# A change to a kernel

A Trainium2 kernel in raw Bass for eight cores. Each change is traced through the code before it is run; then its result is given, and at the end why.

## The inputs

From the reference program:

~~~python
kernel_name = 'mk_adaln_d1_jaxref_1024_bcaef6'
def setup_inputs(seed: int = 0):
    np.random.seed(seed)
    _w = jnp.asarray
    def _L0_attn_setup():
        import jax, jax.numpy as jnp
        import numpy as np
        B, S, H = (8, 1024, 1024)
        HEADS = 8
        HD = H // HEADS
        LAMBDA_INIT = 0.8
        LN_EPS = 1e-05
        key = jax.random.key(seed)
        ks = jax.random.split(key, 16)
        xavier = float(np.sqrt(6.0 / (H + H)))
        inp = {'hidden_states': jax.random.normal(ks[0], (B, S, H), dtype=jnp.float32), 'Wq': jax.random.uniform(ks[1], (H, H), jnp.float32, -xavier, xavier), 'bq': jnp.zeros((H,), jnp.float32), 'Wk': jax.random.uniform(ks[2], (H, H), jnp.float32, -xavier, xavier), 'bk': jnp.zeros((H,), jnp.float32), 'Wv': jax.random.uniform(ks[3], (H, H), jnp.float32, -xavier, xavier), 'bv': jnp.zeros((H,), jnp.float32), 'Wo': jax.random.uniform(ks[4], (H, H), jnp.float32, -xavier, xavier), 'bo': jnp.zeros((H,), jnp.float32), 'lambda_q1': 0.02 * jax.random.normal(ks[5], (HD,), jnp.float32), 'lambda_k1': 0.02 * jax.random.normal(ks[6], (HD,), jnp.float32), 'lambda_q2': 0.02 * jax.random.normal(ks[7], (HD,), jnp.float32), 'lambda_k2': 0.02 * jax.random.normal(ks[8], (HD,), jnp.float32), 'ln_w': jnp.ones((H,), jnp.float32), 'ln_b': jnp.zeros((H,), jnp.float32)}
        return inp
    _L0_attn_in = _L0_attn_setup()
    def _L0_ffn_setup():
        import jax, jax.numpy as jnp
        import numpy as np
        N_EMBD = 1024
        N_STATE = 4096
        key = jax.random.key(seed)
        k_x, k_w1, k_b1, k_w2, k_b2 = jax.random.split(key, 5)
        x = jax.random.normal(k_x, (4, 2048, N_EMBD), dtype=jnp.float32)
        w1 = jax.random.normal(k_w1, (N_EMBD, N_STATE), dtype=jnp.float32) * (1.0 / np.sqrt(N_EMBD))
        b1 = jax.random.normal(k_b1, (N_STATE,), dtype=jnp.float32) * 0.02
        w2 = jax.random.normal(k_w2, (N_STATE, N_EMBD), dtype=jnp.float32) * (1.0 / np.sqrt(N_STATE))
        b2 = jax.random.normal(k_b2, (N_EMBD,), dtype=jnp.float32) * 0.02
        return {'x': x, 'w1': w1, 'b1': b1, 'w2': w2, 'b2': b2}
    _L0_ffn_in = _L0_ffn_setup()
    _L0_c = _w((lambda *s: np.random.randn(*s).astype(np.float32) * 0.05)(8, 1024))
    _L0_wmod = _w((lambda *s: np.random.randn(*s).astype(np.float32) * 0.05)(1024, 6 * 1024) * (1024 ** -0.5))
    _d = {
        "L0_attn_hidden_states": _L0_attn_in["hidden_states"],
        "L0_attn_Wq": _L0_attn_in["Wq"],
        "L0_attn_bq": _L0_attn_in["bq"],
        "L0_attn_Wk": _L0_attn_in["Wk"],
        "L0_attn_bk": _L0_attn_in["bk"],
        "L0_attn_Wv": _L0_attn_in["Wv"],
        "L0_attn_bv": _L0_attn_in["bv"],
        "L0_attn_Wo": _L0_attn_in["Wo"],
        "L0_attn_bo": _L0_attn_in["bo"],
        "L0_attn_lambda_q1": _L0_attn_in["lambda_q1"],
        "L0_attn_lambda_k1": _L0_attn_in["lambda_k1"],
        "L0_attn_lambda_q2": _L0_attn_in["lambda_q2"],
        "L0_attn_lambda_k2": _L0_attn_in["lambda_k2"],
        "L0_attn_ln_w": _L0_attn_in["ln_w"],
        "L0_attn_ln_b": _L0_attn_in["ln_b"],
        "L0_ffn_w1": _L0_ffn_in["w1"],
        "L0_ffn_b1": _L0_ffn_in["b1"],
        "L0_ffn_w2": _L0_ffn_in["w2"],
        "L0_ffn_b2": _L0_ffn_in["b2"],
        "L0_c": _L0_c,
        "L0_wmod": _L0_wmod,
    }
    _x0 = _d["L0_attn_hidden_states"]
    _d["L0_attn_hidden_states"] = jax.random.normal(jax.random.fold_in(jax.random.key(seed), 1), (8, 4096, 1024), dtype=_x0.dtype)
    del _x0
    return _d
~~~

## The kernel

This version passes the check below. Parts that the changes do not touch are left out, as marked.

~~~python
import itertools
import numpy as np
from contextlib import ExitStack
import concourse.bass as bass
import concourse.mybir as mybir
from concourse.bass_utils import run_bass_kernel_spmd
F32 = mybir.dt.float32
BF16 = mybir.dt.bfloat16
AF = mybir.ActivationFunctionType
ALU = mybir.AluOpType
AXX = mybir.AxisListType.X
B, S, H, HEADS, HD, FF = 8, 4096, 1024, 8, 128, 4096
NT = S // 128
KT = H // 128
MT = FF // 128
CW = 512
NC = S // CW
QCW = 1024
NQC = S // QCW
NSEG = HEADS * NQC
NG = NSEG * NT
EPS = 1e-5
ISQ = float(1.0 / np.sqrt(HD))
LAMBDA_INIT = 0.8
OUT_SCALE = 1.0 - LAMBDA_INIT
NEG_HALF_LN_HD = float(-0.5 * np.log(HD))
R0 = 16512
RV = R0 + 65536
RW = RV + 33024
SL = [RW + 32768, RW + 49152, RW + 65536]
EX = SL[2] + 16384
AO = EX + 6144
SQ = AO + 4096
STG = SQ + 2048
CN = STG + 16384
C_C, C_BQ, C_BK, C_LNW, C_LNB, C_B1, C_L = 0, 8, 16, 24, 32, 40, 72
ORDER = [(h, qc) for h in range(6) for qc in range(NQC)]
ORDER += [(h, qc) for qc in range(NQC) for h in (6, 7)]
AVJ = [(0, 0), (0, 129), (0, 258), (1, 0), (1, 129), (1, 258), (2, 0), (2, 129)]
TB = (2, 3, 0, 1)
LAG = 4
class Waits:
    def __init__(self, engine):
        self.engine = engine
        self.passed = {}
    def wait_ge(self, sem, value):
        if self.passed.get(sem.name, 0) < value:
            self.engine.wait_ge(sem, value)
            self.passed[sem.name] = value
def use(atoms, after, before=()):
    return list(before), list(atoms), list(after)
def proj_use(h, c, w, after):
    return use([[("proj", h, c, w, kt)] for kt in range(KT)], [("proj_out", h, c, w)] + after)
def proj_uses(h, between):
    for c in range(NC):
        yield proj_use(h, c, 0, [] if c else [("square", h, c, 0)])
        if c:
            yield use([[("norm", h, c - 1)]], [("norm_out", h, c - 1), ("square", h, c, 0)])
        yield proj_use(h, c, 1, [("square", h, c, 1)])
        yield from between.get(c, ())
    yield use([[("norm", h, NC - 1)]], [("norm_out", h, NC - 1), ("bound_a", h)])
def bound_uses(h):
    yield use([[("bound_b", h)]], [], [])
def mod2_use(j):
    load = [("mod2_load", j + 1)] if j < 7 else []
    if j < 4:
        atoms = [[("mod2", j, i, k4 + k) for k in range(4)] for i in range(4) for k4 in (0, 4)]
        return use(atoms, load + [("mod2_out", j)])
    return use([[("mod2", j, 0, kt)] for kt in range(KT)], load + [("mod2_out", j)])
def head_uses(h):
    between = {1: [mod2_use(2 * h)], 5: [mod2_use(2 * h + 1)]} if h < 4 else {}
    if h >= 1:
        between[0] = bound_uses(h + 1)
    yield from proj_uses(h + 2, between)
def fold_uses():
    for ch in range(2):
        for i in range(2):
            yield use([[("wo_fold", ch, i, kt)] for kt in range(KT)],
                      [("wo_fold_out", ch, i, n) for n in range(KT if i else 1)])
def tile_uses(t):
    def more(n, *steps):
        return list(steps) if t + n < NT else []
    def back(n, *steps):
        return list(steps) if t >= n else []
    yield use([[("wo", t, 0, kt)] for kt in range(KT)],
              [("wo_out", t, 0)] + more(1, ("xg", t + 1))
              + back(1, ("norm2", t - 1), ("h2_store", t - 1)) + more(2, ("x_load", t + 2)))
    yield use([[("wo", t, 1, kt)] for kt in range(KT)],
              [("wo_out", t, 1)] + more(2, ("ao_load", t + 2)) + [("x1_store", t)]
              + more(1, ("ao_stats", t + 1)) + [("x1_stats", t)])
FOLD_IT = 24 * NT + 14
TILE_IT = 26 * NT + 13
AT = {0: [("mod2_load", 0)], 24 * NT: [("wo_load",)],
      26 * NT + 2: [("ao_load", 0), ("ao_load", 1), ("x_load", 0), ("x_load", 1), ("xg", 0)],
      TILE_IT - 2: [("ao_stats", 0)],
      30 * NT + 8: [("h2_load", 0)], 30 * NT + 20: [("h2_mod", 0)]}
for _n in range(16):
    AT[4 * NT + 16 + 34 * _n] = AT.get(4 * NT + 16 + 34 * _n, []) + [("cast", _n)]
for _n in range(8):
    AT[24 * NT + 40 + 8 * _n] = AT.get(24 * NT + 40 + 8 * _n, []) + [("w1_load", _n)]
class Filler:
    def __init__(self, steps):
        self.steps, self.todo = steps, []
        self.atoms = self.after = None
        self.pause, self.credit, self.end = 0, 0.0, 0
    def give(self, uses, end):
        self.todo += uses
        self.end = end
    def left(self):
        return sum(len(a) for _, a, _ in self.todo) + len(self.atoms or ())
    def begin(self):
        before, self.atoms, self.after = self.todo.pop(0)
        self.atoms = list(self.atoms)
        self.steps.extend(before)
    def atom(self):
        self.steps.extend(self.atoms.pop(0))
        if not self.atoms:
            self.steps.extend(self.after)
            self.atoms = None
            self.pause = 2
    def half(self, half, keep=False, least=0):
        if self.pause:
            self.pause -= 1
            return
        if self.atoms is None:
            if not self.todo or keep and len(self.todo[0][1]) == 1:
                return
        room = max(1.0, self.end - half - 2.0 * len(self.todo))
        self.credit = min(2.0, self.credit + self.left() / room)
        n = max(least, int(self.credit))
        for _ in range(n):
            if self.atoms is None:
                if self.pause or not self.todo:
                    break
                self.begin()
            if keep and len(self.atoms) == 1:
                break
            self.credit -= 1.0
            self.atom()
    def rest(self):
        while self.todo or self.atoms:
            if self.atoms is None:
                self.begin()
            self.atom()
        self.pause = 0
def stages():
    steps = []
    fill = Filler(steps)
    tiles = list(range(NT))
    for g in range(NG + 2):
        pos = g % NT
        steps.extend(AT.get(g, ()))
        if g < 24 * NT and g % (NQC * NT) == 0:
            fill.give(head_uses(g // (NQC * NT)), 2 * (g + NQC * NT) - 8)
        elif g == 24 * NT:
            fill.give(bound_uses(7), 2 * FOLD_IT)
        elif g == FOLD_IT:
            fill.give(fold_uses(), 2 * TILE_IT - 8)
        elif g >= TILE_IT and (g - TILE_IT) % 8 == 0 and g < NG - 8:
            fill.give(tile_uses(tiles.pop(0)), 2 * g + 16)
        border = pos < 4 and g >= 4
        if g < NG:
            steps.append(("qk", g))
            fill.half(2 * g, border and pos >= 1, 2 if border and pos == 2 else 0)
        if g == NG:
            steps.append(("avp", g - 2))
        elif g < NG and pos in (1, 3) and g > 1:
            steps.append(("avp", g - 3))
        elif g < NG and pos >= 4:
            steps.append(("av", g - 2))
        if g < NG:
            fill.half(2 * g + 1, border and pos in (1, 2), 1 if border and pos in (0, 2) else 0)
    fill.rest()
    steps.append(("att_end",))
    steps += [("w2_load", 0), ("w2_load", 1)]
    mt = 0
    for t in tiles:
        for _, atoms, after in tile_uses(t):
            for a in atoms:
                steps.extend(a)
            steps.extend(after)
            steps.append(("up", 0, mt))
            mt += 1
    steps += [("w2_load", 2), ("norm2", NT - 1), ("h2_store", NT - 1), ("w2_load", 3)]
    steps += [("up", 0, n) for n in range(mt, MT)]
    return steps
USE_OF = {"proj": 4, "norm": 3, "bound_b": 2, "mod2": 2, "wo_fold": 3, "wo": 3}
def bank_uses(steps):
    uses, last = {}, {}
# ... lines 190 to 196 left out
        key = s[:USE_OF[s[0]]]
        if key in uses:
            continue
        bank = next(cycle)
        by = "A" if s[0] == "bound_b" else "D"
        n_by[by] += 1
        uses[key] = (len(uses), bank, by, n_by[by], last.get(bank))
        last[bank] = key
    return uses, n_by
def build_nc():
    nc = bass.Bass("TRN2", target_bir_lowering=False)
    def din(name, shape):
        return nc.dram_tensor(name, shape, F32, kind="ExternalInput").ap()
# ... lines 210 to 218 left out
    out_d = nc.dram_tensor("out", [S, H], F32, kind="ExternalOutput").ap()
    ao_scr = nc.dram_tensor("ao_scr", [S, H], BF16, kind="Internal").ap()
    x1_scr = nc.dram_tensor("x1_scr", [S, H], F32, kind="Internal").ap()
    g_scr = nc.dram_tensor("g_scr", [2, H], F32, kind="Internal").ap()
    h2_scr = nc.dram_tensor("h2_scr", [S, H], BF16, kind="Internal").ap()
    w1b = nc.dram_tensor("w1b", [H, FF], BF16, kind="Internal").ap()
    w2b = nc.dram_tensor("w2b", [FF, H], BF16, kind="Internal").ap()
    root = ExitStack()
    def at(name, n, dt, off, parts=128):
        return nc.alloc_sbuf_tensor_at(name, [parts, n], dt, offset=off)
# ... lines 229 to 255 left out
    silu_r = at("silu_r", KT * 128, BF16, STG + 8192)
    tg = [at("tg%d" % i, 512, F32, STG + 10240 + 2048 * i) for i in range(2)]
    ln_r = [at("ln_r%d" % i, KT * 128, BF16, STG + 8192 + 2048 * i) for i in range(2)]
    ga_b = at("ga_b", H, F32, STG)
    gabo = at("gabo", H, F32, STG + 4096)
    xo = [at("xo%d" % i, H, F32, RW + 16384 + 4096 * i) for i in range(3)]
    tmp = [at("tmp%d" % i, 512, F32, RW + 28672 + 2048 * i) for i in range(2)]
    aoR = [at("aoR%d" % i, H, BF16, SL[2] + 2048 * i) for i in range(2)]
    aoT = [at("aoT%d" % i, H, BF16, SL[2] + 4096 + 2048 * i) for i in range(2)]
    h2 = [at("h2_%d" % i, H, BF16, STG + 8192 + 2048 * i) for i in range(3)]
    h2F = [at("h2F%d" % i, KT * CW, BF16, o) for i, o in enumerate((SL[2] + 8192, EX))]
    x1f = [at("x1f%d" % i, H, F32, o) for i, o in enumerate(
        (SL[2], SL[2] + 4096, STG + 8192, STG + 12288))]
    gb_b = at("gb_b", H, F32, STG)
    gbb2 = at("gbb2", H, F32, STG + 4096)
    yt = [at("yt%d" % i, 512, F32, EX + 8192 + 2048 * i) for i in range(2)]
    cn_off = [CN]
    def const(name, n, dt):
        size = -(-n * (2 if dt == BF16 else 4) // 32) * 32
        t = at(name, n, dt, cn_off[0])
        cn_off[0] += size
        return t
# ... lines 278 to 280 left out
    vecT = const("vecT", 76, F32)
# ... lines 282 to 298 left out
    rsB = [const("rsB%d" % i, 1, F32) for i in range(4)]
# ... lines 300 to 302 left out
    sc = [root.enter_context(nc.psum_tensor("sc%d" % i, [128, 1024], F32)) for i in range(2)]
    bk = [root.enter_context(nc.psum_tensor("bk%d" % i, [128, 512], F32)) for i in range(4)]
    def bank(i):
        if i < 4:
            return sc[i // 2][:, (i % 2) * 512:(i % 2 + 1) * 512]
        return bk[i - 4][:, :]
    def bank_bf(i):
        return bank(i).bitcast(BF16)
    def sem(name):
        return root.enter_context(nc.semaphore(name))
# ... lines 313 to 317 left out
    d_wms = sem("d_wms")
    d_g = [sem("d_g%d" % i) for i in range(2)]
    d_ao = [sem("d_ao%d" % i) for i in range(2)]
    d_ar = [sem("d_ar%d" % i) for i in range(2)]
    d_xo = [sem("d_xo%d" % i) for i in range(3)]
    d_xs = [sem("d_xs%d" % i) for i in range(3)]
    d_at = [sem("d_at%d" % i) for i in range(2)]
    d_h2 = [sem("d_h2_%d" % i) for i in range(3)]
    d_c = [sem("d_cast%d" % i) for i in range(2)]
    d_w1 = [sem("d_w1_%d" % i) for i in range(8)]
    d_w2 = [sem("d_w2_%d" % i) for i in range(4)]
    d_hf = [sem("d_hf%d" % i) for i in range(2)]
    d_xf = [sem("d_xf%d" % i) for i in range(4)]
# ... lines 331 to 341 left out
        sem(n) for n in ("p_sc", "a_exp", "p_av01", "p_av", "v_rec", "v_av"))
    p_use, v_use, a_use = sem("p_use"), sem("v_use"), sem("a_use")
    v_sq, v_silu, v_tg, v_gate, v_lnr, v_gab, v_ga = (
        sem(n) for n in ("v_sq", "v_silu", "v_tg", "v_gate", "v_lnr", "v_gab", "v_ga"))
    v_aos, v_mB, g_rB = sem("v_aos"), sem("v_mB"), sem("g_rB")
    v_x1s, v_mC, g_rC, g_rt = sem("v_x1s"), sem("v_mC"), sem("g_rC"), sem("g_rt")
    g_xg, g_x1, v_x1, v_h2 = (sem(n) for n in ("g_xg", "g_x1", "v_x1", "v_h2"))
    v_hm, g_gbb, g_xb, p_u, a_u, p_y, v_y, v_f = (
        sem(n) for n in ("v_hm", "g_gbb", "g_xb", "p_u", "a_u", "p_y", "v_y", "v_f"))
    steps = stages()
    uses, n_by = bank_uses(steps)
    use_sem = {"D": v_use, "A": a_use}
    def done_pe(key):
        return uses[key][0] + 1
    def emptied(key):
        return use_sem[uses[key][2]], uses[key][3]
    last_proj = ("proj", 7, NC - 1, 1)
    def wait_x1(e, t):
        e.wait_ge(g_x1, t + 1)
        e.wait_ge(v_x1, t + 1)
    def wait_hT(e, c):
        e.wait_ge(v_hT, c + 1)
        e.wait_ge(a_hT, 3 * c + 3)
    def wait_h(e, t):
        c, i = t // 4, t % 4
        if i < 2:
            e.wait_ge(v_h, 2 * c + i + 1)
        else:
            e.wait_ge(a_h, 2 * c + i - 1)
    def wait_kq(e, h, what, c):
        if h < 2:
            e.wait_ge(a_qk1, 4 * c + 2 * h + what + 1)
        else:
            s, n = emptied(("proj", h, c, what))
            e.wait_ge(s, n)
    def wait_use(e, key):
        e.wait_ge(p_use, done_pe(key))
    def wait_bank(e, key):
        before = uses[key][4]
        b = uses[key][1]
        if before is not None:
            s, n = emptied(before)
            e.wait_ge(s, n)
        elif b == 7:
            e.wait_ge(v_start, 4)
            e.wait_ge(v_nm1, 2 * NC)
            e.wait_ge(a_b4, 2)
        else:
            e.wait_ge(a_exp, NG)
# ... lines 391 to 394 left out
    def seg_of(g):
        return ORDER[g // NT]
    def av_out(m, b):
        n = 3 if b < 2 else 2
        return n, bk[b][:, 0:129 * n].rearrange("p (j c) -> p j c", c=129)
    def tensor_program(tensor):
        pe = Waits(tensor)
        def mm(out, lhsT, rhs, start, stop):
            return tensor.matmul(out, lhsT, rhs, start=start, stop=stop, skip_group_check=True)
        pe.wait_ge(d_vec, 160)
        pe.wait_ge(s_ident, 1)
        mm(bank(7)[:, 0:76], rows[:, :], ident_f[0:76, 0:76], True, True).then_inc(p_start, 1)
        pe.wait_ge(v_start, 2)
        pe.wait_ge(s_const, 2)
        mm(bank(7)[:, 80:82], p2m7[:, :], lam4[:, 0:2], True, True).then_inc(p_start, 1)
        pe.wait_ge(a_start, 1)
        for j in range(16):
# ... lines 412 to 434 left out
        def norms(c):
            for h in range(2):
                for w in range(2):
                    n = 4 * c + 2 * h + w
                    pe.wait_ge(g_sq1, n + 1)
                    if c:
                        pe.wait_ge(v_nm1, 2 * (c - 1) + h + 1)
                    else:
                        pe.wait_ge(v_start, 6)
                    mm(bank(6 + h)[64 * w:64 * w + 64, :], ones64[:, :], sqA[2 * h + w][:, :],
                       True, True).then_inc(p_nm1, 1)
        def qk_first(c, h):
            for w in range(2):
                n = 4 * c + 2 * h + w
                b = 4 + w
                if n >= 2:
                    pe.wait_ge(a_qk1, n - 1)
                pe.wait_ge(d_wa, 32)
                wait_hT(pe, c)
                for kt in range(KT):
                    i = mm(bank(b), W01[w][:, kt * 256 + h * 128:kt * 256 + (h + 1) * 128],
                           hT[:, kt * S + c * CW:kt * S + (c + 1) * CW], kt == 0, kt == KT - 1)
                i.then_inc(p_qk1, 1)
# ... lines 458 to 492 left out
        def av_bank(g, b):
            h, qc = seg_of(g)
            kt = g % NT
            for j in range(3 * b, min(3 * b + 3, 8)):
                off = AVJ[j][1]
                i = mm(bk[b][:, off:off + 129], expT[g % 4][:, j * 128:(j + 1) * 128],
                       v_aug[:, kt * 516 + (h % 4) * 129:kt * 516 + (h % 4 + 1) * 129],
                       kt == 0 and off == 0, kt == NT - 1)
            if b == 2:
                i.then_inc(p_av, 1)
            elif kt == NT - 1:
                i.then_inc(p_av01, 1)
# ... lines 505 to 530 left out
        for step in steps:
# ... lines 532 to 586 left out
            elif kind == "bound_b":
                h = step[1]
                wait_bank(pe, step)
                pe.wait_ge(a_b2, h + 1)
                mm(bank(7)[:, 0:1], p2m7[:, :], bnd[h % 2][:, 2:3], True, True).then_inc(p_use, 1)
            elif kind == "mod2":
                _, j, i, kt = step
# ... lines 594 to 606 left out
                if end:
                    ins.then_inc(p_use, 1)
            elif kind == "wo_fold":
                _, ch, i, kt = step
# ... lines 611 to 617 left out
                if kt == KT - 1:
                    ins.then_inc(p_use, 1)
            elif kind == "wo":
                _, t, ch, kt = step
                key = step[:3]
                b = uses[key][1]
                if kt == 0:
                    wait_bank(pe, key)
                    pe.wait_ge(d_at[t % 2], 16 * (t // 2 + 1))
                    s, n = emptied(("wo_fold", 1, 1))
                    pe.wait_ge(s, n)
                i = mm(bank(b), aoT[t % 2][:, kt * 128:(kt + 1) * 128],
                       Wo_sb[:, kt * H + ch * 512:kt * H + (ch + 1) * 512], kt == 0, kt == KT - 1)
                if kt == KT - 1:
                    i.then_inc(p_use, 1)
            elif kind == "up":
                up(step[1], step[2])
        pe.wait_ge(v_use, n_by["D"])
        pe.wait_ge(v_av, 3 * NSEG)
        for b in range(NC):
# ... lines 638 to 641 left out
    def scalar_program(scalar):
        sa = Waits(scalar)
        def act(out, in_, fn, bias=0.0, scale=1.0):
            return scalar.activation(out, in_, fn, bias=bias, scale=scale)
        scalar.dma_start(bvbc[:, :], bv_d[:].partition_broadcast(128)).then_inc(d_bv, 16)
        sa.wait_ge(v_start, 1)
        act(silu_T[:, :], vecT[:, C_C:C_C + 8], AF.Silu).then_inc(a_start, 1)
        sa.wait_ge(p_start, 2)
        act(lam4[:, 2:4], bank(7)[:, 80:82], AF.Exp, scale=128.0).then_inc(a_start, 1)
        def rstd(c):
            mvv = mvA[c % 2][:, :].rearrange("p (i s) -> p i s", s=2)
            sa.wait_ge(v_mv, 4 * c + 4)
            sa.wait_ge(s_const, 2)
            act(rsA[c % 2][:, :], mvv[:, :, 1], AF.Ln, bias=eps_c[:, 0:1]).then_inc(a_ln, 1)
            sa.wait_ge(a_ln, c + 1)
            act(rsA[c % 2][:, :], rsA[c % 2][:, :], AF.Exp, scale=-0.5).then_inc(a_rs, 1)
        def norm(c):
            sa.wait_ge(g_nm, 2 * c + 2)
            if c:
                sa.wait_ge(p_T, 4 * c)
            for i in (2, 3):
                act(h_bf[i][:, :], xr[(4 * c + i) % 8][:, :], AF.Identity,
                    bias=nmA[c % 2][:, i:i + 1], scale=rsA[c % 2][:, i:i + 1]).then_inc(a_h, 1)
        def hT_out(c):
            for kp in range(1, 4):
                b = TB[kp]
                sa.wait_ge(p_T, 4 * c + kp + 1)
                sa.wait_ge(v_start, 6)
                for k2 in range(2):
                    kt = 2 * kp + k2
                    i = act(hT[:, kt * S + c * CW:kt * S + (c + 1) * CW],
                            bank_bf(b)[:, k2 * 512:(k2 + 1) * 512], AF.Identity,
                            bias=saT[:, kt:kt + 1], scale=caT[:, kt:kt + 1])
                i.then_inc(a_hT, 1)
        def qk_out(c, h):
            for w, (dst, col) in enumerate(((kS[h], C_BK), (qS[h], C_BQ))):
                sa.wait_ge(p_qk1, 4 * c + 2 * h + w + 1)
                act(dst[:, c * CW:(c + 1) * CW], bank(4 + w), AF.Identity,
                    bias=vecT[:, col + h:col + h + 1]).then_inc(a_qk1, 1)
        rstd(0)
        norm(0)
# ... lines 683 to 693 left out
        def bound_ln(h):
            sa.wait_ge(v_b1, h + 1)
            act(bnd[h % 2][:, 2:3], bnd[h % 2][:, 1:2], AF.Ln).then_inc(a_b2, 1)
# ... lines 697 to 701 left out
        def gelu(b, mt):
            n = MT * b + mt
            sa.wait_ge(p_u, n + 1)
            act(g_sb[mt][:, :], bank(n % 3), AF.Gelu,
                bias=vecT[:, C_B1 + mt:C_B1 + mt + 1]).then_inc(a_u, 1)
        for step in steps:
# ... lines 708 to 729 left out
    def vector_program(vector):
        ve = Waits(vector)
        def tt(out, a, b, op):
            return vector.tensor_tensor(out, a, b, op)
        def ts(out, a, s1, s2, op0, op1=None):
            if op1 is None:
                return vector.tensor_scalar(out, a, s1, None, op0)
            return vector.tensor_scalar(out, a, s1, s2, op0, op1)
        def stt(out, a, s, b, op0, op1):
            return vector.scalar_tensor_tensor(out, a, s, b, op0, op1)
# ... lines 740 to 755 left out
        def stats(c, tiles):
            for i in tiles:
                t = 4 * c + i
                x = xr[t % 8]
                ve.wait_ge(d_x[t % 8], 16 * (t // 8 + 1))
                vector.bn_stats(bst[:, 12 * i:12 * i + 6], x[:, 0:512])
                vector.bn_stats(bst[:, 12 * i + 6:12 * i + 12], x[:, 512:1024]).then_inc(v_bn, 1)
                ve.wait_ge(v_bn, t + 1)
                vector.bn_aggr(mvA[c % 2][:, 2 * i:2 * i + 2],
                               bst[:, 12 * i:12 * i + 12]).then_inc(v_mv, 1)
        def norm(c):
            ve.wait_ge(a_rs, c + 1)
            if c:
                ve.wait_ge(p_T, 4 * c)
            for i in range(2):
                ts(h_bf[i][:, :], xr[(4 * c + i) % 8][:, :], mvA[c % 2][:, 2 * i:2 * i + 1],
                   rsA[c % 2][:, i:i + 1], ALU.subtract, ALU.mult).then_inc(v_h, 1)
        def hT_out(c):
            ve.wait_ge(p_T, 4 * c + 1)
            ve.wait_ge(v_start, 6)
            for kt in range(2):
                i = ts(hT[:, kt * S + c * CW:kt * S + (c + 1) * CW],
                       bank_bf(2)[:, kt * 512:(kt + 1) * 512], caT[:, kt:kt + 1],
                       saT[:, kt:kt + 1], ALU.mult, ALU.add)
            i.then_inc(v_hT, 1)
        def norms_out(c):
            for h in range(2):
                ve.wait_ge(p_nm1, 4 * c + 2 * h + 2)
                vector.reduce_max(nmx[h][:, c:c + 1], bank(6 + h), axis=AXX).then_inc(v_nm1, 1)
        def wv_combine(q):
            ve.wait_ge(d_wv[q], 16)
            ve.wait_ge(v_start, 4)
            for kt in (2 * q, 2 * q + 1):
                stt(Wvc[:, kt * CW:(kt + 1) * CW], wvv[:, kt, CW:H], lamneg[:, 0:1],
                    wvv[:, kt, 0:CW], ALU.mult, ALU.add).then_inc(v_wvc, 1)
        def v_out(c):
            ve.wait_ge(v_start, 5)
            for i in range(4):
                t = 4 * c + i
                ve.wait_ge(p_v, t + 1)
                tt(v_aug[:, t * 516:(t + 1) * 516].rearrange("p (j c) -> p j c", j=4)[:, :, 0:128],
                   bank(2 + i % 2).rearrange("p (j c) -> p j c", j=4),
                   bveff[:, :].rearrange("p (j c) -> p j c", j=4), ALU.add).then_inc(v_v, 1)
        def bound_max(h):
            r = h % 2
            vector.reduce_max(bnd[r][:, 0:1], nmx[r][:, :], axis=AXX).then_inc(v_b0, 1)
            ve.wait_ge(v_b0, h + 1)
            ts(bnd[r][:, 1:2], bnd[r][:, 0:1], 1e-30, None, ALU.max).then_inc(v_b1, 1)
# ... lines 804 to 836 left out
        def row_stats(o, src, mv, s_bn, s_mv, n):
            vector.bn_stats(bst[:, o:o + 6], src[:, 0:512])
            vector.bn_stats(bst[:, o + 6:o + 12], src[:, 512:1024]).then_inc(s_bn, 1)
            ve.wait_ge(s_bn, n)
            vector.bn_aggr(mv[:, :], bst[:, o:o + 12]).then_inc(s_mv, 1)
        def modulate(b):
            ve.wait_ge(d_hf[b % 2], 16 * (b // 2 + 1))
            for kt in range(KT):
                v = h2F[b % 2][:, kt * CW:(kt + 1) * CW]
                i = ts(v, v, cbT[:, kt:kt + 1], sbT[:, kt:kt + 1], ALU.mult, ALU.add)
            i.then_inc(v_hm, 1)
        n_gab = 0
        for step in steps:
# ... lines 850 to 900 left out
            elif kind == "mod2_out":
                j = step[1]
                wait_use(ve, ("mod2", j))
                if j < 2:
                    vector.tensor_copy(sbT[:, 4 * j:4 * j + 4], bank(7)[:, 0:4]).then_inc(v_use, 1)
                elif j < 4:
                    ts(cbT[:, 4 * j - 8:4 * j - 4], bank(7)[:, 0:4], 1.0, None,
                       ALU.add).then_inc(v_use, 1)
                else:
                    if j > 4:
                        ve.wait_ge(d_g[(j - 1) % 2], 16 * ((j - 1) // 2 - 1))
                    ts(tg[0][:, :], bank(7), 0.0, 2.0, ALU.is_ge, ALU.mult)
                    vector.tensor_copy(tg[1][:, :], bank(7)).then_inc(v_use, 1)
                    ve.wait_ge(*emptied(("mod2", j)))
                    stt(tg[1][:, :], tg[1][:, :], -1.0, tg[1][:, :], ALU.mult,
                        ALU.max).then_inc(v_tg, 1)
# ... lines 917 to 919 left out
                    stt(tg[0][:, :], tg[0][:, :], -1.0, tg[1][:, :], ALU.add,
                        ALU.mult).then_inc(v_gate, 1)
            elif kind == "wo_load":
                wait_use(ve, ("mod2", 7))
                for i in range(2):
                    ve.wait_ge(d_g[i], 32)
                for i, (col, f) in enumerate(((C_LNB, OUT_SCALE), (C_LNW, 2.0 ** -10))):
                    ts(ln_r[i][:, :].rearrange("p (k n) -> p k n", k=KT),
                       vecT[:, col:col + 8].unsqueeze(2).to_broadcast([128, KT, 128]), f, None,
                       ALU.mult).then_inc(v_lnr, 1)
            elif kind == "wo_fold_out":
                _, ch, i, kt = step
                key = ("wo_fold", ch, i)
                cs = slice(ch * 512, (ch + 1) * 512)
                wait_use(ve, key)
                if i == 0:
                    ve.wait_ge(d_bo, 16)
                    ve.wait_ge(d_ga, 16)
                    tt(gabo[:, cs], bank(7), gabo[:, cs], ALU.add).then_inc(v_use, 1)
                    ve.wait_ge(*emptied(key))
                    n_gab += 1
                    tt(gabo[:, cs], gabo[:, cs], ga_b[:, cs], ALU.mult).then_inc(v_gab, 1)
                    ve.wait_ge(v_gab, n_gab)
                    ts(ga_b[:, cs], ga_b[:, cs], OUT_SCALE, None, ALU.mult).then_inc(v_ga, 1)
                else:
                    w = Wo_sb[:, kt * H + ch * 512:kt * H + (ch + 1) * 512]
                    ins = stt(w, w, vecT[:, C_LNW + kt:C_LNW + kt + 1], bank(7), ALU.mult,
                              ALU.subtract)
                    if kt == KT - 1:
                        ins.then_inc(v_use, 1)
            elif kind == "ao_stats":
                t = step[1]
                ve.wait_ge(d_ar[t % 2], 16 * (t // 2 + 1))
                row_stats(24 * (t % 2), aoR[t % 2], mvB[t % 4], v_aos, v_mB, t + 1)
            elif kind == "x1_stats":
                t = step[1]
                wait_x1(ve, t)
                row_stats(24 * (t % 2) + 12, xo[t % 3], mvC[t % 4], v_x1s, v_mC, t + 1)
            elif kind == "wo_out":
                _, t, ch = step
                key = ("wo", t, ch)
                cs = slice(ch * 512, (ch + 1) * 512)
                wait_use(ve, key)
                ve.wait_ge(g_rB, t + 1)
                ve.wait_ge(v_ga, 2)
                if t >= 1 and ch == 0:
                    ve.wait_ge(g_x1, t)
                stt(tmp[ch][:, :], bank(uses[key][1]), rsB[t % 4][:, 0:1], ga_b[:, cs], ALU.mult,
                    ALU.mult).then_inc(v_use, 1)
                if ch == 1:
                    ve.wait_ge(*emptied(key))
                    ve.wait_ge(g_xg, t + 1)
                    tt(xo[t % 3][:, cs], xo[t % 3][:, cs], tmp[ch][:, :], ALU.add).then_inc(v_x1, 1)
            elif kind == "norm2":
                t = step[1]
                ve.wait_ge(g_rC, t + 1)
                if t >= 3:
                    ve.wait_ge(d_h2[t % 3], 16 * (t // 3))
                ts(h2[t % 3][:, :], xo[t % 3][:, :], mvC[t % 4][:, 0:1], rsC[t % 4][:, 0:1],
                   ALU.subtract, ALU.mult).then_inc(v_h2, 1)
            elif kind == "h2_mod":
                modulate(step[1])
        modulate(1)
        ve.wait_ge(d_ga, 32)
        for t in range(NT):
            if t % 4 == 0 and 4 <= t < NT - 4:
                modulate(t // 4 + 1)
            for ch in range(2):
                n = 2 * t + ch
                cs = slice(ch * 512, (ch + 1) * 512)
                ve.wait_ge(p_y, n + 1)
                tt(yt[ch][:, :], bank(3 + n % 4), gb_b[:, cs], ALU.mult).then_inc(v_y, 1)
                ve.wait_ge(v_y, n + 1)
                ve.wait_ge(g_xb, t + 1)
                tt(x1f[t % 4][:, cs], x1f[t % 4][:, cs], yt[ch][:, :], ALU.add).then_inc(v_f, 1)
    def gpsimd_program(gpsimd):
        po = Waits(gpsimd)
# ... lines 997 to 1001 left out
        gpsimd.memset(nh_c[:, :], -0.5)
        gpsimd.memset(nhl_c[:, :], NEG_HALF_LN_HD).then_inc(s_const, 1)
        for j in range(4):
            if j == 3:
# ... lines 1006 to 1011 left out
        def rstd(c):
            mvv = mvA[c % 2][:, :].rearrange("p (i s) -> p i s", s=2)
            po.wait_ge(a_rs, c + 1)
            gpsimd.tensor_tensor(nmA[c % 2][:, :], mvv[:, :, 0], rsA[c % 2][:, :],
                                 ALU.mult).then_inc(g_nm, 1)
            po.wait_ge(g_nm, 2 * c + 1)
            gpsimd.tensor_scalar(nmA[c % 2][:, :], nmA[c % 2][:, :], -1.0, None,
                                 ALU.mult).then_inc(g_nm, 1)
        def squares(c, h):
            for w, dst in enumerate((kS[h], qS[h])):
                n = 4 * c + 2 * h + w
                src = dst[:, c * CW:(c + 1) * CW]
                po.wait_ge(a_qk1, n + 1)
                if c:
                    po.wait_ge(p_nm1, n - 3)
                gpsimd.tensor_tensor(sqA[2 * h + w][:, :], src, src, ALU.mult).then_inc(g_sq1, 1)
        rstd(0)
        rstd(1)
        for c in range(NC):
            squares(c, 0)
            squares(c, 1)
            if c + 2 < NC:
                rstd(c + 2)
        po.wait_ge(v_wvc, KT)
        gpsimd.memset(v_aug[:, :].rearrange("p (t c) -> p t c", c=129)[:, :, 128:129],
                      1.0).then_inc(g_ones, 1)
        po.wait_ge(v_h, 2 * NC)
        po.wait_ge(a_h, 2 * NC)
        for i in range(2):
            gpsimd.dma_start(Wre[i][:, :].rearrange("p (k n) -> p k n", k=KT),
                             Wkqd[i][:, :, 256:H]).then_inc(d_wb, 16)
        n_rt = 0
        for step in steps:
            kind = step[0]
            if kind == "mod2_load":
                j = step[1]
                col = (3 * H, 4 * H, 2 * H, 5 * H)[j // 2] + (j % 2) * 512
                if j:
                    wait_use(po, ("mod2", j - 1))
                else:
                    po.wait_ge(p_T, 4 * NC)
                gpsimd.dma_start(wms[:, :].rearrange("p (k n) -> p k n", k=KT),
                                 wmod_d[:, col:col + 512].rearrange("(k p) n -> p k n", p=128)
                                 ).then_inc(d_wms, 16)
            elif kind == "wo_load":
                wait_use(po, last_proj)
                gpsimd.dma_start(Wo_sb[:, :].rearrange("p (k n) -> p k n", k=KT),
                                 Wo_d[:, :].rearrange("(k p) n -> p k n", p=128)).then_inc(d_wo, 16)
            elif kind == "cast":
                n = step[1]
                rows_of = slice(128 * (n % 8), 128 * (n % 8 + 1))
                if n < 8:
                    gpsimd.dma_start(w1b[rows_of, :], w1_d[rows_of, :]).then_inc(d_c[0], 16)
                else:
                    gpsimd.dma_start(w2b[512 * (n - 8):512 * (n - 7), :].rearrange("(p k) n -> p (k n)", k=4),
                                     w2_d[512 * (n - 8):512 * (n - 7), :].rearrange("(p k) n -> p (k n)", k=4)
                                     ).then_inc(d_c[1], 16)
            elif kind == "xg":
                t = step[1]
                po.wait_ge(d_xo[t % 3], 16 * (t // 3 + 1))
                po.wait_ge(v_ga, 2)
                gpsimd.tensor_tensor(xo[t % 3][:, :], xo[t % 3][:, :], gabo[:, :],
                                     ALU.add).then_inc(g_xg, 1)
            elif kind == "wo_out":
                _, t, ch = step
                cs = slice(ch * 512, (ch + 1) * 512)
                if ch == 0:
                    po.wait_ge(*emptied(("wo", t, ch)))
                    po.wait_ge(g_xg, t + 1)
                    gpsimd.tensor_tensor(xo[t % 3][:, cs], xo[t % 3][:, cs], tmp[ch][:, :],
                                         ALU.add).then_inc(g_x1, 1)
            elif kind == "ao_stats":
                t = step[1]
                po.wait_ge(v_mB, t + 1)
                gpsimd.tensor_scalar(rsB[t % 4][:, :], mvB[t % 4][:, 1:2], EPS, None,
                                     ALU.add).then_inc(g_rt, 1)
                n_rt += 1
                po.wait_ge(g_rt, n_rt)
                gpsimd.tensor_tensor(rsB[t % 4][:, :], rsB[t % 4][:, :], nh_c[:, :],
                                     ALU.pow).then_inc(g_rB, 1)
            elif kind == "x1_stats":
                t = step[1]
                po.wait_ge(v_mC, t + 1)
                gpsimd.tensor_scalar(rsC[t % 4][:, :], mvC[t % 4][:, 1:2], EPS, None,
                                     ALU.add).then_inc(g_rt, 1)
                n_rt += 1
                po.wait_ge(g_rt, n_rt)
                gpsimd.tensor_tensor(rsC[t % 4][:, :], rsC[t % 4][:, :], nh_c[:, :],
                                     ALU.pow).then_inc(g_rC, 1)
        po.wait_ge(d_ga, 32)
        po.wait_ge(d_bo, 32)
        gpsimd.tensor_tensor(gbb2[:, :], gbb2[:, :], gb_b[:, :], ALU.mult).then_inc(g_gbb, 1)
        po.wait_ge(g_gbb, 1)
        for t in range(NT):
            po.wait_ge(d_xf[t % 4], 16 * (t // 4 + 1))
            gpsimd.tensor_tensor(x1f[t % 4][:, :], x1f[t % 4][:, :], gbb2[:, :],
                                 ALU.add).then_inc(g_xb, 1)
    def sync_program(sync):
        sp = Waits(sync)
        for off, n, d in ((C_C, 8, c_d), (C_BQ, 8, bq_d), (C_BK, 8, bk_d), (C_LNW, 8, lnw_d),
                          (C_LNB, 8, lnb_d), (C_B1, 32, b1_d)):
            sync.dma_start(rows[off:off + n, :], d[:].rearrange("(k p) -> k p", p=128)).then_inc(d_vec, 16)
        for i, d in enumerate((lq1_d, lk1_d, lq2_d, lk2_d)):
            sync.dma_start(rows[C_L + i:C_L + i + 1, :], d[None, :]).then_inc(d_vec, 16)
        def x_first(c):
            for i in range(4):
                t = 4 * c + i
                if t >= 8:
                    wait_h(sp, t - 8)
                if c:
                    sp.wait_ge(d_wm[3], 16)
                sync.dma_start(xr[t % 8][:, :], x_d[t * 128:(t + 1) * 128, :]).then_inc(d_x[t % 8], 16)
        x_first(0)
        x_first(1)
# ... lines 1126 to 1144 left out
        for step in steps:
# ... lines 1146 to 1159 left out
            elif kind == "wo_load":
                wait_use(sp, ("mod2", 7))
                for i in range(2):
                    sp.wait_ge(d_g[i], 16)
                sync.dma_start(ga_b[:, :], g_scr[0, :].partition_broadcast(128)).then_inc(d_ga, 16)
                sync.dma_start(gabo[:, :], bo_d[:].partition_broadcast(128)).then_inc(d_bo, 16)
            elif kind == "ao_load":
                t = step[1]
                for m in (24 + 2 * (t // 8), 25 + 2 * (t // 8)):
                    sp.wait_ge(d_ao[m % 2], 16 * (m // 2 + 1))
                sp.wait_ge(p_sc, 24 * NT)
                if t >= 2:
                    sp.wait_ge(v_aos, t - 1)
                    wait_use(sp, ("wo", t - 2, 1))
                sync.dma_start(aoR[t % 2][:, :], ao_scr[t * 128:(t + 1) * 128, :]).then_inc(d_ar[t % 2], 16)
                sync.dma_start_transpose(aoT[t % 2][:, :].rearrange("p (k n) -> p k n", k=KT),
                                         ao_scr[t * 128:(t + 1) * 128, :]).then_inc(d_at[t % 2], 16)
            elif kind == "x_load":
                t = step[1]
                wait_use(sp, last_proj)
                if t >= 3:
                    sp.wait_ge(d_xs[t % 3], 16 * (t // 3))
                    sp.wait_ge(v_h2, t - 2)
                sync.dma_start(xo[t % 3][:, :], x_d[t * 128:(t + 1) * 128, :]).then_inc(d_xo[t % 3], 16)
            elif kind == "x1_store":
                t = step[1]
                wait_x1(sp, t)
                sync.dma_start(x1_scr[t * 128:(t + 1) * 128, :], xo[t % 3][:, :]).then_inc(d_xs[t % 3], 16)
            elif kind == "h2_store":
                t = step[1]
                sp.wait_ge(v_h2, t + 1)
                sync.dma_start(h2_scr[t * 128:(t + 1) * 128, :], h2[t % 3][:, :]).then_inc(d_h2[t % 3], 16)
            elif kind == "h2_load":
                h2_load(step[1])
# ... lines 1194 to 1201 left out
            elif kind == "w2_load":
# ... lines 1203 to 1206 left out
                elif n == 2:
                    wait_use(sp, ("wo", NT - 1, 1))
                else:
                    sp.wait_ge(v_h2, NT)
                    for t in range(NT - 3, NT):
                        sp.wait_ge(d_xs[t % 3], 16 * (t // 3 + 1))
# ... lines 1213 to 1217 left out
        for j in (6, 7):
            sp.wait_ge(d_g[j % 2], 32)
        sp.wait_ge(v_use, n_by["D"])
        sync.dma_start(gb_b[:, :], g_scr[1, :].partition_broadcast(128)).then_inc(d_ga, 16)
        sync.dma_start(gbb2[:, :], b2_d[:].partition_broadcast(128)).then_inc(d_bo, 16)
        def x1_load(t):
            if t >= 4:
                sp.wait_ge(d_so[t % 4], 16 * (t // 4))
            sync.dma_start(x1f[t % 4][:, :], x1_scr[t * 128:(t + 1) * 128, :]).then_inc(d_xf[t % 4], 16)
        h2_load(1)
        for b in range(NC):
# ... lines 1229 to 1249 left out
_NC_CACHE = None
def kernel(**inputs):
    global _NC_CACHE
    if _NC_CACHE is None:
        _NC_CACHE = build_nc()
# ... lines 1255 to 1292 left out
~~~

## The check

Each version is built for the chip and then run in the instruction-level simulator with its race detector on. The run must end, and the outputs must be finite and agree with the reference within bounds. A version can fail by a data race, a semaphore race, a deadlock, NaN or inf, wrong values, a read of memory that it has not written, or a refusal by the build. The simulator fills memory that was never written with NaN and refuses most reads of bytes that still belong to an earlier tile. The race detector takes semaphore waits and drains, with what follows from them, as order. Queue order serves between TensorE's matmuls and transposes, except in the row-tile case below; on another engine it does not order a compute instruction's write after an earlier compute instruction's read, whatever the distance. It also counts as data races, when nothing orders them, two engines on one PSUM bank and 32-partition quadrant, reads included; two matmuls from different row tiles of one tiling mode into one bank and quadrant; and two Pool instructions in which different Q7 cores both read or both write the same 16 partitions, the cores being counted from each operand's start partition. A wait on an engine's compute instruction covers its earlier compute instructions. Most reads of SBUF or PSUM bytes last written under another tensor's name are refused, padding included.

## Change 1, to the kernel above

~~~diff
--- before.py
+++ after.py
@@ -82,16 +82,19 @@
         return list(steps) if t + n < NT else []
     def back(n, *steps):
         return list(steps) if t >= n else []
+    n = 3 if t >= NT - 10 else 2
     yield use([[("wo", t, 0, kt)] for kt in range(KT)],
               [("wo_out", t, 0)] + more(1, ("xg", t + 1))
               + back(1, ("norm2", t - 1), ("h2_store", t - 1)) + more(2, ("x_load", t + 2)))
     yield use([[("wo", t, 1, kt)] for kt in range(KT)],
-              [("wo_out", t, 1)] + more(2, ("ao_load", t + 2)) + [("x1_store", t)]
+              [("wo_out", t, 1)] + more(n, ("aoT_load", t + n), ("aoR_load", t + n))
+              + [("x1_store", t)]
               + more(1, ("ao_stats", t + 1)) + [("x1_stats", t)])
 FOLD_IT = 24 * NT + 14
 TILE_IT = 26 * NT + 13
 AT = {0: [("mod2_load", 0)], 24 * NT: [("wo_load",)],
-      26 * NT + 2: [("ao_load", 0), ("ao_load", 1), ("x_load", 0), ("x_load", 1), ("xg", 0)],
+      26 * NT + 2: [("aoR_load", 0), ("aoT_load", 0), ("aoR_load", 1), ("aoT_load", 1),
+                   ("x_load", 0), ("x_load", 1), ("xg", 0)],
       TILE_IT - 2: [("ao_stats", 0)],
       30 * NT + 8: [("h2_load", 0)], 30 * NT + 20: [("h2_mod", 0)]}
 for _n in range(16):
@@ -172,15 +175,19 @@
             fill.half(2 * g + 1, border and pos in (1, 2), 1 if border and pos in (0, 2) else 0)
     fill.rest()
     steps.append(("att_end",))
-    steps += [("w2_load", 0), ("w2_load", 1)]
+    steps += [("aoT_load", NT - 8), ("aoR_load", NT - 8), ("w2_load", 0), ("w2_load", 1)]
     mt = 0
     for t in tiles:
+        if t == NT - 8:
+            steps += [("up", 0, n) for n in range(mt, mt + 4)]
+            mt += 4
         for _, atoms, after in tile_uses(t):
             for a in atoms:
                 steps.extend(a)
             steps.extend(after)
-            steps.append(("up", 0, mt))
-            mt += 1
+            n_up = 1 if t >= NT - 8 else 2
+            steps += [("up", 0, n) for n in range(mt, mt + n_up)]
+            mt += n_up
     steps += [("w2_load", 2), ("norm2", NT - 1), ("h2_store", NT - 1), ("w2_load", 3)]
     steps += [("up", 0, n) for n in range(mt, MT)]
     return steps
@@ -259,9 +266,9 @@
     ga_b = at("ga_b", H, F32, STG)
     gabo = at("gabo", H, F32, STG + 4096)
     xo = [at("xo%d" % i, H, F32, RW + 16384 + 4096 * i) for i in range(3)]
-    tmp = [at("tmp%d" % i, 512, F32, RW + 28672 + 2048 * i) for i in range(2)]
+    wf = [at("wf%d" % i, 512, F32, RW + 28672 + 2048 * i) for i in range(2)]
     aoR = [at("aoR%d" % i, H, BF16, SL[2] + 2048 * i) for i in range(2)]
-    aoT = [at("aoT%d" % i, H, BF16, SL[2] + 4096 + 2048 * i) for i in range(2)]
+    aoT = [at("aoT%d" % i, H, BF16, o) for i, o in enumerate((SL[2] + 4096, SL[2] + 6144, SQ))]
     h2 = [at("h2_%d" % i, H, BF16, STG + 8192 + 2048 * i) for i in range(3)]
     h2F = [at("h2F%d" % i, KT * CW, BF16, o) for i, o in enumerate((SL[2] + 8192, EX))]
     x1f = [at("x1f%d" % i, H, F32, o) for i, o in enumerate(
@@ -321,7 +328,7 @@
     d_ar = [sem("d_ar%d" % i) for i in range(2)]
     d_xo = [sem("d_xo%d" % i) for i in range(3)]
     d_xs = [sem("d_xs%d" % i) for i in range(3)]
-    d_at = [sem("d_at%d" % i) for i in range(2)]
+    d_at = [sem("d_at%d" % i) for i in range(3)]
     d_h2 = [sem("d_h2_%d" % i) for i in range(3)]
     d_c = [sem("d_cast%d" % i) for i in range(2)]
     d_w1 = [sem("d_w1_%d" % i) for i in range(8)]
@@ -345,7 +352,8 @@
         sem(n) for n in ("v_sq", "v_silu", "v_tg", "v_gate", "v_lnr", "v_gab", "v_ga"))
     v_aos, v_mB, g_rB = sem("v_aos"), sem("v_mB"), sem("g_rB")
     v_x1s, v_mC, g_rC, g_rt = sem("v_x1s"), sem("v_mC"), sem("g_rC"), sem("g_rt")
-    g_xg, g_x1, v_x1, v_h2 = (sem(n) for n in ("g_xg", "g_x1", "v_x1", "v_h2"))
+    g_xg, v_h2 = sem("g_xg"), sem("v_h2")
+    v_wf, v_wo = sem("v_wf"), sem("v_wo")
     v_hm, g_gbb, g_xb, p_u, a_u, p_y, v_y, v_f = (
         sem(n) for n in ("v_hm", "g_gbb", "g_xb", "p_u", "a_u", "p_y", "v_y", "v_f"))
     steps = stages()
@@ -357,8 +365,7 @@
         return use_sem[uses[key][2]], uses[key][3]
     last_proj = ("proj", 7, NC - 1, 1)
     def wait_x1(e, t):
-        e.wait_ge(g_x1, t + 1)
-        e.wait_ge(v_x1, t + 1)
+        e.wait_ge(*emptied(("wo", t, 1)))
     def wait_hT(e, c):
         e.wait_ge(v_hT, c + 1)
         e.wait_ge(a_hT, 3 * c + 3)
@@ -623,10 +630,9 @@
                 b = uses[key][1]
                 if kt == 0:
                     wait_bank(pe, key)
-                    pe.wait_ge(d_at[t % 2], 16 * (t // 2 + 1))
-                    s, n = emptied(("wo_fold", 1, 1))
-                    pe.wait_ge(s, n)
-                i = mm(bank(b), aoT[t % 2][:, kt * 128:(kt + 1) * 128],
+                    pe.wait_ge(d_at[t % 3], 16 * (t // 3 + 1))
+                    pe.wait_ge(v_wo, 2 * KT)
+                i = mm(bank(b), aoT[t % 3][:, kt * 128:(kt + 1) * 128],
                        Wo_sb[:, kt * H + ch * 512:kt * H + (ch + 1) * 512], kt == 0, kt == KT - 1)
                 if kt == KT - 1:
                     i.then_inc(p_use, 1)
@@ -943,10 +949,16 @@
                     ts(ga_b[:, cs], ga_b[:, cs], OUT_SCALE, None, ALU.mult).then_inc(v_ga, 1)
                 else:
                     w = Wo_sb[:, kt * H + ch * 512:kt * H + (ch + 1) * 512]
-                    ins = stt(w, w, vecT[:, C_LNW + kt:C_LNW + kt + 1], bank(7), ALU.mult,
-                              ALU.subtract)
-                    if kt == KT - 1:
+                    ins = stt(wf[kt % 2][:, :], w, vecT[:, C_LNW + kt:C_LNW + kt + 1], bank(7),
+                              ALU.mult, ALU.subtract)
+                    if kt < KT - 1:
+                        ins.then_inc(v_wf, 1)
+                        ve.wait_ge(v_wf, (KT - 1) * ch + kt + 1)
+                    else:
                         ins.then_inc(v_use, 1)
+                        ve.wait_ge(*emptied(key))
+                    ve.wait_ge(v_ga, ch + 1)
+                    tt(w, wf[kt % 2][:, :], ga_b[:, cs], ALU.mult).then_inc(v_wo, 1)
             elif kind == "ao_stats":
                 t = step[1]
                 ve.wait_ge(d_ar[t % 2], 16 * (t // 2 + 1))
@@ -961,15 +973,9 @@
                 cs = slice(ch * 512, (ch + 1) * 512)
                 wait_use(ve, key)
                 ve.wait_ge(g_rB, t + 1)
-                ve.wait_ge(v_ga, 2)
-                if t >= 1 and ch == 0:
-                    ve.wait_ge(g_x1, t)
-                stt(tmp[ch][:, :], bank(uses[key][1]), rsB[t % 4][:, 0:1], ga_b[:, cs], ALU.mult,
-                    ALU.mult).then_inc(v_use, 1)
-                if ch == 1:
-                    ve.wait_ge(*emptied(key))
-                    ve.wait_ge(g_xg, t + 1)
-                    tt(xo[t % 3][:, cs], xo[t % 3][:, cs], tmp[ch][:, :], ALU.add).then_inc(v_x1, 1)
+                ve.wait_ge(g_xg, t + 1)
+                stt(xo[t % 3][:, cs], bank(uses[key][1]), rsB[t % 4][:, 0:1], xo[t % 3][:, cs],
+                    ALU.mult, ALU.add).then_inc(v_use, 1)
             elif kind == "norm2":
                 t = step[1]
                 ve.wait_ge(g_rC, t + 1)
@@ -1072,14 +1078,6 @@
                 po.wait_ge(v_ga, 2)
                 gpsimd.tensor_tensor(xo[t % 3][:, :], xo[t % 3][:, :], gabo[:, :],
                                      ALU.add).then_inc(g_xg, 1)
-            elif kind == "wo_out":
-                _, t, ch = step
-                cs = slice(ch * 512, (ch + 1) * 512)
-                if ch == 0:
-                    po.wait_ge(*emptied(("wo", t, ch)))
-                    po.wait_ge(g_xg, t + 1)
-                    gpsimd.tensor_tensor(xo[t % 3][:, cs], xo[t % 3][:, cs], tmp[ch][:, :],
-                                         ALU.add).then_inc(g_x1, 1)
             elif kind == "ao_stats":
                 t = step[1]
                 po.wait_ge(v_mB, t + 1)
@@ -1163,17 +1161,23 @@
                     sp.wait_ge(d_g[i], 16)
                 sync.dma_start(ga_b[:, :], g_scr[0, :].partition_broadcast(128)).then_inc(d_ga, 16)
                 sync.dma_start(gabo[:, :], bo_d[:].partition_broadcast(128)).then_inc(d_bo, 16)
-            elif kind == "ao_load":
+            elif kind in ("aoR_load", "aoT_load"):
                 t = step[1]
+                rows_of = slice(t * 128, (t + 1) * 128)
                 for m in (24 + 2 * (t // 8), 25 + 2 * (t // 8)):
                     sp.wait_ge(d_ao[m % 2], 16 * (m // 2 + 1))
                 sp.wait_ge(p_sc, 24 * NT)
-                if t >= 2:
-                    sp.wait_ge(v_aos, t - 1)
-                    wait_use(sp, ("wo", t - 2, 1))
-                sync.dma_start(aoR[t % 2][:, :], ao_scr[t * 128:(t + 1) * 128, :]).then_inc(d_ar[t % 2], 16)
-                sync.dma_start_transpose(aoT[t % 2][:, :].rearrange("p (k n) -> p k n", k=KT),
-                                         ao_scr[t * 128:(t + 1) * 128, :]).then_inc(d_at[t % 2], 16)
+                if kind == "aoR_load":
+                    if t >= 2:
+                        sp.wait_ge(v_aos, t - 1)
+                    sync.dma_start(aoR[t % 2][:, :], ao_scr[rows_of, :]).then_inc(d_ar[t % 2], 16)
+                else:
+                    if t >= 3:
+                        wait_use(sp, ("wo", t - 3, 1))
+                    else:
+                        wait_use(sp, ("norm", 7, NC - 1))
+                    sync.dma_start_transpose(aoT[t % 3][:, :].rearrange("p (k n) -> p k n", k=KT),
+                                             ao_scr[rows_of, :]).then_inc(d_at[t % 3], 16)
             elif kind == "x_load":
                 t = step[1]
                 wait_use(sp, last_proj)
~~~

### Trace

1. The diff, hunk by hunk.
 - `tile_uses`: look-ahead `n` is 2, or 3 for t >= 22; `ao_load` splits into `aoT_load` and `aoR_load`.
 - `AT[26*NT+2]`: the first loads are split the same way.
 - `stages` tail: explicit loads of tile 24 after `att_end`; `up` steps redistributed.
 - SBUF: `tmp` becomes `wf` at the same bytes; `aoT` gains a third slot at `SQ`; `d_at` grows to 3.
 - Semaphores: `g_x1` and `v_x1` go, `v_wf` and `v_wo` come; `wait_x1` becomes `emptied(("wo", t, 1))`.
 - PE `wo`: slots t % 3, wait `v_wo >= 2*KT`.
 - Vector: `wo_fold_out` also multiplies by `ga_b`; `wo_out` becomes one `stt` into `xo`.
 - Pool: the `wo_out` branch is removed.
 - Sync: two load branches.

2. Is each tile loaded exactly once? TILE_IT = 845 and NG = 1024. Tiles are given at g = 845, 853, ..., 1013, which is 22 tiles, 0 to 21. AT loads 0 and 1. Tiles 0 to 21 with n = 2 load 2 to 23. The tail loads 24. Tiles 22 to 28 with n = 3 load 25 to 31, and `more(3)` stops t = 29. `fill.rest()` completes tile 21 before the load of 24 is listed. No gap and no repeat.

3. The `up` count. Tiles 22 and 23 have four uses with two each: mt = 8. At t = 24 four more: 12. Tiles 24 to 31 give 16 uses with one each: 28. The final `range(mt, MT)` gives 28 to 31. All 32 appear in ascending order, so `gelu`'s `p_u >= n + 1` stays in step. The body of `up` is left out, as is the place of `g_sb`. The 32 `g_sb` blocks are 1 KiB each, but the address is not printed.

4. Does the third `aoT` slot meet other users of `SQ`? The slot is 1024 bf16, 2048 bytes, exactly SQ to STG. The declarations of lines 229 to 255 are left out; the name and `square` steps point to the squares buffer. Tile 2's load waits `("norm", 7, NC - 1)`, the last PE use that consumes squares, and that matmul follows the square writes it reads. At the other end, `yt[1]` starts at EX+10240 = AO+4096 = SQ. The last reader of slot 2 is `wo` tile 29. Vector writes `yt[1]` after `p_y >= 2`, from a later PE instruction, and a wait on an engine's compute instruction covers its earlier compute instructions. `h2F[1]` ends at EX+8192, short of SQ.

5. Slot reuse and counts for `aoT`. Tile 3: sync waits `wo` (0,1) and refills slot 0, then PE waits `d_at[0] >= 32`. Tile 24: sync waits (21,1), slot 0, value 144. Tile 31: waits (28,1), slot 1, value 176. PE waited for the preceding fill of a slot before reading it, so two fills never share a semaphore in flight. All these transposes are issued on sync; the Trainium skill on DMA warns about transposes in flight on different streams, and one issuing queue here is one stream.

6. Could `aoR_load` at distance 3 hang? Tile 22 issues load 25, waiting `v_aos >= 24`, which is `ao_stats(23)`, listed after it in the same `after`. Vector reaches that after `wo_out(22,1)`, needing `g_xg >= 23`, `g_rB >= 23` and `d_ar[1]` for tile 23, issued at tile 21. `x_load(22)` was issued at tile 20. Pool's `ao_stats(22)` came at tile 21. Vector's intervening `norm2(21)` needs Pool's `x1_stats(21)` and an old `h2_store`. None depends on the blocked `x1_store(22)`, so sync resumes. Load 24 waits `v_aos >= 23`, from tile 21's list.

7. Are the `ao_scr` rows of tile 24 stored? For t = 24, m = 30 and 31, so both `d_ao` must reach 256. The storing branch in sync is left out. On sync, only `w2_load` steps used to stand between `att_end` and `ao_load` 24, apart from tile 22's own steps; no attention step follows `att_end`. The wait itself still protects the read.

8. `wo_fold_out`, for ch 0. Vector order: stt0 writes `wf[0]` (v_wf 1), wait 1, tt0 reads `wf[0]`, stt1 writes `wf[1]` (2), wait 2, tt1, stt2 writes `wf[0]`. Is stt2's write ordered after tt0's read? Queue order alone would not do. The wait for v_wf 2 is met by stt1, which stands after tt0, and covers it. For kt = 7 the wait for 7 covers tt5. After stt7 the wait is on `v_use`, which covers tt6 before ch 1 reuses `wf[0]`. For ch 1 the value is 7 + kt + 1: 8 to 14, matching the increments. Its first stt's wait covers ch 0's tt7 before `wf[1]` is rewritten.

9. The weights and gate. `w` is overwritten after its own stt was awaited; PE finished the column sums of that half before `wait_use(ve, key)` passed. `ga_b[cs]` is scaled under `v_ga`, and `v_ga >= ch + 1` precedes the read. `v_wo` reaches 16, and PE waits 16 before `wo`. Bank 7 is released by stt7, the last PSUM reader. Operand types are legal: one PSUM input per stt, fp32 `wf`, bf16 out to `Wo_sb`.

10. Do `wf` bytes hold live data at fold time? Formerly they were first written at tile time. They lie at RW+28672, beyond `xo`, which ends there, and beyond a 16 KiB `Wo_sb` if that starts at RW (declaration left out). Earlier projection weights were last read by PE before the fold matmuls, whose completion vector awaits. `w2_load` 3 waits `v_h2 >= 32`, after every `wf` access.

11. `wo_out` and the lost waits. Pool adds `gabo` to `xo`, g_xg t+1; vector then does xo = bank * rsB + xo per half, in place and element-aligned. Algebra: (y * rsB) * ga equals (W * ga) product times rsB, since `ga_b` varies by column only. The extra factor is applied before the bf16 rounding, so still one rounding from `wf`. `wait_x1` on `v_use` for (t,1) covers the earlier ch 0 write, for `x1_store` and `x1_stats`. `norm2` follows the latter on vector. `x_load` still waits `d_xs` and `v_h2`, so `xo` reuse keeps its guard. Dropping `g_x1` is harmless because `tmp` and Pool's add are gone.

12. Tail overlays. `gb_b` over `ga_b` and `gbb2` over `gabo` load after all `v_use`; vector by then passed every `g_xg` and every fold multiply. `x1f[0]` and `[1]` over `aoR` and `aoT` follow the same wait; `ao_stats(31)` is earlier on vector.

13. Weighing: no fault appears in the printed lines. The riskiest new access is the transpose into `aoT[2]` at `SQ`, closed by `wait_use(sp, ("norm", 7, NC - 1))`; next is the reuse of `wf`, closed by `ve.wait_ge(v_wf, (KT - 1) * ch + kt + 1)`. The forecast is a pass, with residual doubt from hidden buffer declarations.

Verdict before the run: it passes the check (chance of passing: 87 in 100).

### Result

The version passed the check.

## Why change 1 passed

A near version deadlocked:

~~~text
DeadlockException: Deadlock detected!
simulate(): machine quiescent with 5 timeline(s) still parked — deadlock:
  Core 0: SP waits for an instruction of its own.
  Core 0: SP is stuck at I-413 (EventSemaphore, just before kernel.py:1178): d_ao1 (Sem127) is 208 and must be >= 224. SP I-425 (DMACopy, kernel.py:1148) would add 16, but comes 12 instructions after this wait, on the same engine; 2 more instructions would add to it.
[cut]
~~~

From that version to this one:

~~~diff
--- before.py
+++ after.py
@@ -83,9 +83,10 @@
     def back(n, *steps):
         return list(steps) if t >= n else []
+    n = 3 if t >= NT - 10 else 2
     yield use([[("wo", t, 0, kt)] for kt in range(KT)],
               [("wo_out", t, 0)] + more(1, ("xg", t + 1))
               + back(1, ("norm2", t - 1), ("h2_store", t - 1)) + more(2, ("x_load", t + 2)))
     yield use([[("wo", t, 1, kt)] for kt in range(KT)],
-              [("wo_out", t, 1)] + more(3, ("aoT_load", t + 3)) + more(2, ("aoR_load", t + 2))
+              [("wo_out", t, 1)] + more(n, ("aoT_load", t + n), ("aoR_load", t + n))
               + [("x1_store", t)]
               + more(1, ("ao_stats", t + 1)) + [("x1_stats", t)])
@@ -93,5 +94,5 @@
 TILE_IT = 26 * NT + 13
 AT = {0: [("mod2_load", 0)], 24 * NT: [("wo_load",)],
-      26 * NT + 2: [("aoR_load", 0), ("aoT_load", 0), ("aoR_load", 1), ("aoT_load", 1), ("aoT_load", 2),
+      26 * NT + 2: [("aoR_load", 0), ("aoT_load", 0), ("aoR_load", 1), ("aoT_load", 1),
                    ("x_load", 0), ("x_load", 1), ("xg", 0)],
       TILE_IT - 2: [("ao_stats", 0)],
@@ -175,5 +176,5 @@
     fill.rest()
     steps.append(("att_end",))
-    steps += [("w2_load", 0), ("w2_load", 1)]
+    steps += [("aoT_load", NT - 8), ("aoR_load", NT - 8), ("w2_load", 0), ("w2_load", 1)]
     mt = 0
     for t in tiles:
~~~

The riskiest place is the look-ahead of the transposed load. Sync waits on `d_ao` for segments m = `24 + 2 * (t // 8)` and the next, and sync itself issues the stores that raise it, so the load must stand after those stores in the step list.

In the near version `d_ao1` stood at 208 and had to reach 224 = 16·14, which is m = 27, so the load is of a tile from 8 to 15. `Waits` emits a wait only for a value not yet passed, so the first load of that group makes it. That is `aoT_load` 8, which `more(3, ("aoT_load", t + 3))` puts in tile 5's list. Tile 5 is given at g = 885 and paced to end near 893, but segment 27 ends at g = 895. The message says the store, I-425, comes 12 instructions later on the same engine: 208 + 16 = 224, never reached.

Here `n = 3 if t >= NT - 10 else 2` puts load 8 in tile 6 (given at 893, paced to near 901), load 16 in tile 14 (near 965, after 959). Load 24 needs m = 30 and 31, so it stands after `att_end`, where `fill.rest()` has emptied tile 21. From tile 22 no attention segment is left, and distance 3 is safe. The rule, a queue blocked on its own later instruction, comes from the message.

The trace in hindsight. The forecast was right. Step 7 came nearest to the deciding point: it formed m = 30 and 31 for tile 24 and placed that load after `att_end`. It did not test the same wait at the other group borders, loads 8 and 16; the near version's look-ahead broke at load 8; step 13 named the `SQ` slot and `wf` reuse instead. Step 6 looked for a hang only through `v_aos`. Steps 3, 4, 7 and 10 lean on left-out lines (`g_sb`, the squares buffer, the store branch, the `Wo_sb` address). The result settles those doubts for the simulator; the chip was not run.

To carry over. When a load is moved earlier on a queue that also issues the stores it waits for, place both in the step list at every group border (here loads 8, 16 and 24), not only at the last one.
